# A change to a kernel

A Trainium2 kernel in raw Bass. Each change is traced through the code before it is run; then its result is given, and at the end why.

## The inputs

From the reference program:

~~~python
kernel_name = 'mk_gnn_ffn_d1_gnn_r8_1ae234'
~~~

The reference program's inputs, by name, type and shape:

~~~text
x: float32 [6250, 512]
src: int32 [100000]
dst: int32 [100000]
edge_attr_8: float32 [100000, 8]
L0_gnn_Wq: float32 [512, 512]
L0_gnn_bq: float32 [512]
L0_gnn_Wk: float32 [512, 512]
L0_gnn_bk: float32 [512]
L0_gnn_Wv: float32 [512, 512]
L0_gnn_bv: float32 [512]
L0_gnn_Wo: float32 [512, 512]
L0_gnn_bo: float32 [512]
L0_ffn_Wa: float32 [3, 160, 160]
L0_ffn_ba: float32 [3, 160]
L0_ffn_Ws: float32 [3, 160, 160]
L0_ffn_bs: float32 [3, 160]
~~~

## The kernel

This version passes the check below. Parts that the changes do not touch are left out, as marked.

~~~python
import concourse.bass as bass
from concourse import mybir
from contextlib import ExitStack
class Queue:
    def __init__(self, eng):
        self.eng, self.reached = eng, {}
    def wait_ge(self, sem, value):
        if value > self.reached.get(sem.name, 0):
            self.eng.wait_ge(sem, value)
            self.reached[sem.name] = value
def build(nc, x, src, dst, attr, wq, bq, wk, bk, wv, bv, wo, bo, waT, ba, wsT, bs, out):
    f32, i32 = mybir.dt.float32, mybir.dt.int32
    bf16, u16 = mybir.dt.bfloat16, mybir.dt.uint16
    ALU, ACT, AX = mybir.AluOpType, mybir.ActivationFunctionType, mybir.AxisListType
    N, E, D = 6250, 100000, 512
    W = 49
    TS = 782
    T = 832
    NB = T // 16
    NH = T // 8
    REC = 10
    YW = 520
    BIG = 1.0e30
    rows_of = [min(128, N - 128 * w) for w in range(W)]
    FULL = 127 * TS
# ... lines 26 to 32 stand in the diff
    ctx = ExitStack()
    with ctx:
        def sb(name, shape, dt):
            return ctx.enter_context(nc.sbuf_tensor(name, shape, dt))
        def dram(name, shape, dt):
            return nc.dram_tensor(name, shape, dt, kind="Internal").ap()
        def sem(name):
            return ctx.enter_context(nc.semaphore(name))
        def sems(name, n):
            return [sem(f"{name}{i}") for i in range(n)]
        Qd = dram("q_scratch", (W * 128, D), f32)
        Kd = dram("k_scratch", (N, D), f32)
        Vd = dram("v_scratch", (N, YW), f32)
        recd = dram("rec_scratch", (128 * T, REC), f32)
        loTd = dram("lo_rows", (TS * 128,), bf16)
        srcTd = dram("src_rows", (TS * 128,), u16)
# ... lines 49 to 52 left out
        R1 = sb("R1", [128, W * YW], f32)
        R2 = sb("R2", [128, T * REC], f32)
        R3 = sb("R3", [128, TS * REC], f32)
        rowR = sb("rowR", [128, 2, 2048], bf16)
        ident = sb("ident", [128, 128], f32)
        iotaF = sb("iotaF", [128, 128], f32)
# ... lines 59 to 67 left out
        one1 = sb("one1", [128, 1], f32)
        PS = ctx.enter_context(nc.psum_tensor("banks", [128, 8 * 512], f32))
        BK = [PS[:, 512 * i:512 * i + 512] for i in range(8)]
        def carve(base, start=0):
            at = [start]
            def take(n, dt=f32):
                words = n if dt in (f32, i32) else (n + 1) // 2
                v = base[:, at[0]:at[0] + words]
                at[0] += words
                assert at[0] <= base.shape[1], (base.name, at[0])
                return v if dt == f32 else v.bitcast(dt)
            return take
        def bcast_last(ap, n, m):
            return ap.rearrange("p (t a) -> p t a", a=1).broadcast_to([128, n, m])
        a = carve(R1)
        iotaI = a(128).bitcast(i32)
        pI = a(1).bitcast(i32)
        a(3)
        low = a(128)
        upp = a(128)
        onesf = a(128)
        W3 = [a(2048).rearrange("p (c n) -> p c n", c=4) for _ in range(3)]
        Bs = a(1536, bf16)
        ar = carve(R2)
        Bt = [ar(3 * 48, bf16).rearrange("p (r n) -> p r n", r=3) for _ in range(2)]
        Bf = [ar(48) for _ in range(2)]
        Br = [ar(48) for _ in range(2)]
        srcI = a(TS).bitcast(i32)
        dstI = a(TS).bitcast(i32)
        tI = a(TS).bitcast(i32)
# ... lines 98 to 103 stand in the diff
        at8 = R2[:, 0:TS * 8]
        loF = rec[:, :, 8]
        stl = a(7 * 128, bf16).rearrange("p (c n) -> p c n", c=7)
        stu = a(7 * 128, u16).rearrange("p (c n) -> p c n", c=7)
        f_ = carve(fw)
        W0 = f_(320)
        W0b = W0.bitcast(bf16)[:, 0:320]
        W1a = f_(192)
        W1s = f_(192)
        W1b = f_(320)
        W2t = f_(12)
        b01 = f_(6)
# ... lines 116 to 123 stand in the diff
        GB = a2(8 * W).rearrange("p (t n) -> p t n", n=W)
        rank = a2(2 * 8).rearrange("p (a t) -> p a t", a=2)
        psel = a2(2 * 8).rearrange("p (a t) -> p a t", a=2)
        sm = [a2(8) for _ in range(6)]
        ridx = small[:, 64:96].bitcast(i32).rearrange("p (a t) -> p a t", a=4)
        scr = [a2(128) for _ in range(2)]
        xin = [ar(512) for _ in range(3)]
        xT = [a2(512).rearrange("p (c n) -> p c n", c=4) for _ in range(2)]
        stg = [a2(512), a2(512), a2(YW)]
        stV = stg[2].rearrange("p (h d) -> p h d", d=65)
        rowsS = [ar(1024, u16) for _ in range(3)]
        rowsL = [rowR[:, i // 2, 1024 * (i % 2):1024 * (i % 2) + 1024] for i in range(4)]
        st6 = small[:, 0:12].rearrange("p (a n) -> p a n", a=2)
        mv = small[:, 12:16].rearrange("p (a n) -> p a n", a=2)
# ... lines 138 to 149 left out
        GK = (1, 2, 6)
        s_iota = sem("s_iota")
        s_cv = sem("s_cv")
# ... lines 153 to 155 left out
        s_edge = sem("s_edge")
        s_bias = sem("s_bias")
        s_tr, s_trv, s_rows = sem("s_tr"), sem("s_trv"), sem("s_rows")
        s_fwz, s_fw = sem("s_fwz"), sem("s_fw")
        s_bl, s_bv, s_brow = sem("s_bl"), sem("s_bv"), sem("s_brow")
        s_hv, s_habs, s_ha, s_hp, s_hist = sem("s_hv"), sem("s_habs"), sem("s_ha"), sem("s_hp"), sem("s_hist")
        s_x = sems("s_xin", 3)
        s_ln, s_lnq, s_lnd = sem("s_ln"), sem("s_lnq"), sem("s_lnd")
        s_pt, s_xT, s_pj, s_stv = sem("s_pt"), sem("s_xT"), sem("s_pj"), sem("s_stv")
        s_st = sems("s_st", 3)
        s_htot, s_hcopy = sem("s_htot"), sem("s_hcopy")
        s_wid, s_widr = sem("s_wid"), sem("s_widr")
        s_rl, s_rs = sems("s_rl", 4), sems("s_rs", 3)
        s_ab, s_sh, s_at = sem("s_ab"), sem("s_sh"), sem("s_at")
# ... lines 170 to 179 stand in the diff
            unit_s[c, 0] = first
            first += 1
            if c % 8 < 7:
                unit_s[c, 1] = first
                first += 1
        assert first >= UNITS
        sc_at = [16 * sum(chn[i] for i in range(c % 4, c + 1, 4)) for c in range(NCH)]
        rank_at = [sum(chn[:c + 1]) for c in range(NCH)]
        def pv_unit(u):
            return divmod(u, 4)
        Qall = R1[:, 0:W * 512].rearrange("p (w n) -> p w n", n=512)
        L = R3[:, 0:T * 8].rearrange("p (b t h) -> p b t h", h=8, t=16)
        recS = R2[:, :].rearrange("p (b t r) -> p b t r", t=16, r=REC)
        recT = R2[:, :].rearrange("p (t r) -> p t r", r=REC)
        cw = carve(small, 1792)
        Wp = [cw(320, bf16) for _ in range(3)]
        Wr = cw(320)
        sel = [cw(36, bf16).rearrange("p (i j f) -> p i j f", i=3, j=3) for _ in range(3)]
# ... lines 198 to 209 left out
        b = carve(R2)
        KR = 16
        Kr = [b(1024) for _ in range(KR // 2)]
        ohT = [small[:, 1024 * i:1024 * i + 1024].rearrange("p (t n) -> p t n", n=128) for i in range(2)]
        c5 = carve(R3, T * 8)
        Lr = [c5(128).rearrange("p (t h) -> p t h", h=8) for _ in range(2)]
        ZB = c5(2 * 180).rearrange("p (k n) -> p k n", k=2)
        sfr = [c5(130, bf16) for _ in range(2)]
# ... lines 218 to 229 left out
        b7 = carve(R2)
        VR = 16
        s_v2 = s_k + sems("s_v2", VR - KR // 2)
        v_base = [16 * T // (KR // 2) if i < KR // 2 else 0 for i in range(VR)]
        Vr = [b7(YW) for _ in range(VR)]
        ohTb = [small[:, 2048 + 512 * i:2560 + 512 * i].bitcast(bf16).rearrange("p (t n) -> p t n", n=128) for i in range(2)]
        EZ = c5(248)
        Yall = R1[:, :].rearrange("p (w n) -> p w n", n=YW)
        YB = [PS[:, 0:1024], PS[:, 1024:2048], PS[:, 2048:3072]]
# ... lines 239 to 248 left out
        d = carve(R2)
        e_ = carve(R3)
# ... lines 251 to 253 left out
        xr = [d(512) for _ in range(XR)]
        yn = [d(512) for _ in range(2)]
        yT = [d_(512).rearrange("p (c n) -> p c n", c=4) for d_ in (d, d, e_, e_)]
        xn = [e_(512) for _ in range(4)]
        h1 = [e_(512) for _ in range(3)]
        h2 = [e_(512) for _ in range(3)]
        FT = e_(512, bf16)
        sc = [e_(192) for _ in range(SR)]
        yd = [e_(16) for _ in range(2)]
# ... lines 263 to 278 left out
        def _(e):
            q = Queue(e)
            q.wait_ge(s_z, 1)
            for p0, p1 in ((0, 112), (112, 127)):
                e.dma_start(srcI[p0:p1, :], src[p0 * TS:p1 * TS].rearrange("(p t) -> p t", t=TS)).then_inc(s_src, 16)
            e.dma_start(srcI[127:128, 0:TAIL], src[FULL:E].rearrange("(p t) -> p t", p=1)).then_inc(s_src, 16)
            q.wait_ge(s_z, 2)
            for p0, p1 in ((0, 112), (112, 127)):
                e.dma_start(dstI[p0:p1, :], dst[p0 * TS:p1 * TS].rearrange("(p t) -> p t", t=TS)).then_inc(s_dst, 16)
            e.dma_start(dstI[127:128, 0:TAIL], dst[FULL:E].rearrange("(p t) -> p t", p=1)).then_inc(s_dst, 16)
            q.wait_ge(s_iota, 3)
            for p0, p1 in ((0, 112), (112, 127)):
                e.dma_start(at8[p0:p1, :], attr[p0 * TS:p1 * TS, :].rearrange("(p t) h -> p (t h)", t=TS)).then_inc(s_attr, 16)
            e.dma_start(at8[127:128, 0:TAIL * 8], attr[FULL:E, :].rearrange("(p t) h -> p (t h)", p=1)).then_inc(s_attr, 16)
            for n, w_ in enumerate((wq, wk, wv)):
                e.dma_start(W3[n], w_.rearrange("(c p) n -> p c n", p=128)).then_inc(s_wqkv, 16)
            q.wait_ge(s_trv, 14)
            for st, dd in ((stl, loTd), (stu, srcTd)):
                e.dma_start(dd[0:768 * 128].rearrange("(c p n) -> p c n", p=128, n=128), st[:, 0:6, :]).then_inc(s_rows, 16)
                e.dma_start(dd[768 * 128:TS * 128].rearrange("(p n) -> p n", n=128), st[0:14, 6, :]).then_inc(s_rows, 16)
# ... lines 299 to 320 left out
            for i, b_ in enumerate((bq, bk, bv)):
# ... lines 322 to 324 left out
            e.dma_start(recd.rearrange("(p a n) r -> p a (n r)", p=128, n=32),
                        defT.rearrange("p (a n) -> p a n", a=1).broadcast_to([128, T // 32, 32 * REC])).then_inc(s_def, 16)
# ... lines 327 to 329 left out
            for pi_, (wT, bb) in enumerate(((waT, ba), (wsT, bs))):
                for k_, r_ in enumerate((0, 1, 35, 36)):
                    wload(W0[k_:k_ + 1, 128 * pi_:128 * pi_ + 128], wT[0, r_:r_ + 1, 0:128])
                    wload(W0[k_:k_ + 1, 256 + 32 * pi_:288 + 32 * pi_], wT[0, r_:r_ + 1, 128:160])
# ... lines 334 to 343 left out
                wload(b2r[:, 2 * pi_:2 * pi_ + 2], bb[2:3, 100:102].broadcast_to([128, 2]))
# ... lines 345 to 352 left out
            for k_ in range(NCH):
                if k_ in unit_h:
                    unit(unit_h[k_])
# ... lines 356 to 358 left out
            e.dma_start(widr[:, :], widd[0:T].rearrange("(a t) -> a t", a=1).broadcast_to([8, T])).then_inc(s_widr, 16)
            def s_rows_of(c):
                n = chn[c]
# ... lines 362 to 364 left out
                e.dma_start(rowsL[c % 4][:, 0:128 * n], loTd[1024 * c:1024 * c + 128 * n]
                            .rearrange("(a n) -> a n", a=1).broadcast_to([128, 128 * n])).then_inc(s_rl[c % 4], 16)
                if c >= 3:
                    q.wait_ge(s_rank, rank_at[c - 3])
                e.dma_start(rowsS[c % 3][:, 0:128 * n], srcTd[1024 * c:1024 * c + 128 * n]
                            .rearrange("(a n) -> a n", a=1).broadcast_to([128, 128 * n])).then_inc(s_rs[c % 3], 16)
# ... lines 371 to 384 left out
            q.wait_ge(s_rank, TS)
            e.dma_start(R2[:, :], recd.rearrange("(p t) r -> p (t r)", p=128)).then_inc(s_rec, 16)
# ... lines 387 to 390 left out
            def rows2(b_):
                e.dma_start(rowR[:, b_ % 2, :], loSd[2048 * b_:2048 * b_ + 2048]
                            .rearrange("(a n) -> a n", a=1).broadcast_to([128, 2048])).then_inc(s_r[b_ % 2], 16)
            def flags(b_):
                e.dma_start(sfr[b_ % 2][:, 0:128], sfd[2048 * b_:2048 * b_ + 2048].rearrange("(t a n) -> t a n", a=1, n=128)
                            .broadcast_to([16, 8, 128])).then_inc(s_sf[b_ % 2], 16)
# ... lines 397 to 408 left out
            e.dma_start(tAB[0:8, :, :], endd.rearrange("(a k t) -> a k t", a=1, k=2)[:, :, 0:T].broadcast_to([8, 2, T])).then_inc(s_lfe, 16)
# ... lines 410 to 447 left out
                        f_load(w)
            for w in pair(G - 1):
                f_store(w)
            for g in range(G - 4, G):
                q.wait_ge(s_out[g % 4], 32 * (g // 4) + 16 * len(pair(g)))
        @block.gpsimd
        def _(e):
            q = Queue(e)
            last_rec, last_node = e.alloc_register("last_rec"), e.alloc_register("last_node")
            e.reg_mov(last_rec, 128 * T - 1)
            e.reg_mov(last_node, N - 1)
            e.iota(iotaI, pattern=[[1, 128]], base=0, channel_multiplier=0).then_inc(s_iota, 1)
            e.iota(pI, pattern=[[0, 1]], base=0, channel_multiplier=1).then_inc(s_iota, 1)
            e.memset(R2[:, TAIL * 8:TS * 8], 0.0).then_inc(s_iota, 1)
# ... lines 462 to 474 stand in the diff
                q.wait_ge(s_bias, 1)
                q.wait_ge(s_def, 16)
                q.wait_ge(s_ridx, c + 1)
                for j in range(chn[c]):
                    e.indirect_dma_start(recd, bass.IndirectOffsetOnAxis(ap=ridx[:, c % 4, j:j + 1], axis=0), rec[:, 8 * c + j, :], None,
                                         bounds_check=last_rec, oob_is_err=False).then_inc(s_sc[c % 4], 16)
            q.wait_ge(s_loS, 2)
            q.wait_ge(s_L, 1)
            q.wait_ge(s_wb, 8)
            for i in range(3):
                q.wait_ge(s_st[i], 16 * W)
            q.wait_ge(s_pj, 3 * W)
            q.wait_ge(s_stv, 3 * W)
            for t in range(T):
# ... lines 489 to 493 left out
            e.memset(R1[:, 0:YP * YW], 0.0).then_inc(s_y0p, 1)
# ... lines 495 to 507 left out
        def _(e):
            q = Queue(e)
            def unit(u):
# ... lines 511 to 522 left out
                n = rows_of[w]
                i = 3 * w + m
                bank = BK[4 + i % 2]
                to, of = stg[m][0:n, :], bank[0:n, :]
                if m == 2:
                    to, of = stV[0:n, :, 0:64], of.rearrange("p (h d) -> p h d", d=64)
                q.wait_ge(s_pj, i + 1)
                q.wait_ge(s_st[i % 3], 16 * (i // 3))
                e.activation(to, of, ACT.Copy, scale=0.125 if m == 0 else 1.0).then_inc(s_stv, 1)
            def ln_root(w):
                n, k = rows_of[w], w % 2
                q.wait_ge(s_ln, 3 * w + 3)
                e.activation(rs[0:n, k, 1:2], rs[0:n, k, 0:1], ACT.Sqrt).then_inc(s_lnq, 1)
            nabs = 0
            for c in range(NCH + AHEAD):
# ... lines 538 to 555 stand in the diff
                n = chn[c]
                q.wait_ge(s_rl[c % 4], 16 * (c // 4 + 1))
                q.wait_ge(s_sg, c - 2)
                e.activation(AT[c % 3][:, 0:n, :], rowsL[c % 4][:, 0:128 * n].rearrange("p (t n) -> p t n", n=128),
                             ACT.Abs, bias=npidx[:, 0:1]).then_inc(s_at, 1)
                q.wait_ge(s_at, 2 * c + 1)
                e.activation(AT[c % 3][:, 0:n, :], AT[c % 3][:, 0:n, :], ACT.Relu, bias=one1[:, 0:1], scale=-1.0).then_inc(s_at, 1)
            s_at_of(0)
            s_at_of(1)
            for c in range(NCH):
                if c + 2 < NCH:
                    s_at_of(c + 2)
                for k in range(2):
                    if (c, k) in unit_s:
                        unit(unit_s[c, k])
            q.wait_ge(s_pj, 3 * W)
            q.wait_ge(s_psel, NCH)
            q.wait_ge(s_rank, TS)
# ... lines 574 to 588 left out
            def one_hot_T(h_):
# ... lines 590 to 598 left out
                e.activation(ohT[h_ % 2], rowR[:, b_ % 2, 1024 * (h_ % 2):1024 * (h_ % 2) + 1024].rearrange("p (t n) -> p t n", n=128),
                             ACT.Abs, bias=npidx[:, 0:1]).then_inc(s_oh, 1)
                q.wait_ge(s_oh, 2 * h_ + 1)
                e.activation(ohT[h_ % 2], ohT[h_ % 2], ACT.Relu, bias=one1[:, 0:1], scale=-1.0).then_inc(s_oh, 1)
            def clear_some(i):
                zz = iotaF[:, 0:120].rearrange("p (a n) -> p a n", a=1).broadcast_to([128, 13, 120])
                w0 = YP + 3 * i
                q.wait_ge(s_q1, T)
                e.activation(R1[:, w0 * YW:(w0 + 3) * YW].rearrange("p (a n) -> p a n", n=120), zz, ACT.Copy, scale=0.0).then_inc(s_y0a, 1)
# ... lines 608 to 629 left out
            def p2_pva(t):
# ... lines 631 to 633 left out
                for h in range(HA2, 8):
                    ins = e.activation(heads(Vr[t % VR], h, h + 1), heads(Vr[t % VR], h, h + 1), ACT.Copy, scale=ph[:, h:h + 1])
                ins.then_inc(s_pva, 1)
# ... lines 637 to 653 left out
            def f_FT(g):
                FB = BK[3].bitcast(bf16)
                for i, w in enumerate(pair(g)):
# ... lines 657 to 662 left out
                    ins = e.copy(o, v)
                ins.then_inc(s_FT, 1)
            def f_h1r(g):
                C = 256 * len(pair(g))
                for k_, m_ in enumerate((128, 128, 64)):
                    q.wait_ge(s_h1, 3 * g + k_ + 1)
                    q.wait_ge(s_h2, 3 * g)
                    e.activation(h1[k_][0:m_, 0:C], BK[4 + k_][0:m_, 0:C], ACT.Relu, bias=b01[0:m_, k_:k_ + 1]).then_inc(s_h1r, 1)
            def f_h2r(g, k_):
                C = 256 * len(pair(g))
                m_ = 64 if k_ == 2 else 128
                q.wait_ge(s_h2, 3 * g + k_ + 1)
                q.wait_ge(s_h3, g)
                e.activation(h2[k_][0:m_, 0:C], BK[4 + k_][0:m_, 0:C], ACT.Relu, bias=b01[0:m_, 3 + k_:4 + k_]).then_inc(s_h2r, 1)
# ... lines 677 to 706 left out
        def _(e):
            q = Queue(e)
            nv = 0
            e.memset(srcI[:, TAIL:TS], 8191).then_inc(s_z, 1)
            e.memset(dstI[:, TAIL:TS], 0).then_inc(s_z, 1)
            q.wait_ge(s_iota, 1)
            e.tensor_copy(iotaF[:, :], iotaI).then_inc(s_cv, 1)
# ... lines 714 to 716 left out
            e.tensor_scalar(ident[:, :], iotaF[:, :], pidx[:, 0:1], None, ALU.is_equal).then_inc(s_cv, 1)
            e.tensor_scalar(low, iotaF[:, :], pidx[:, 0:1], None, ALU.is_lt).then_inc(s_cv, 1)
            e.tensor_scalar(upp, iotaF[:, :], pidx[:, 0:1], None, ALU.is_gt).then_inc(s_cv, 1)
            e.memset(onesf, 1.0).then_inc(s_cv, 1)
            e.memset(ones[:, :], 1.0).then_inc(s_cv, 1)
            e.tensor_scalar(npidx[:, :], pidx[:, 0:1], -1.0, None, ALU.mult).then_inc(s_cv, 1)
            e.memset(one1[:, :], 1.0).then_inc(s_cv, 1)
            for t_ in (W1a, W1s, W1b, W2t, b01, b2r):
                e.memset(t_, 0.0).then_inc(s_fwz, 1)
            q.wait_ge(s_src, 48)
            e.tensor_copy(srcF, srcI).then_inc(s_v, 1)
            e.tensor_scalar(tI, srcI, 7, None, ALU.logical_shift_right).then_inc(s_v, 1)
            nv += 2
            q.wait_ge(s_v, nv)
            e.tensor_copy(hiF, tI).then_inc(s_edge, 1)
            q.wait_ge(s_edge, 1)
            e.scalar_tensor_tensor(rec[:, :, 8:9].rearrange("p t a -> p (t a)"), hiF, -128.0, srcF, ALU.mult, ALU.add).then_inc(s_edge, 1)
# ... lines 734 to 739 stand in the diff
                n = min(128, TS - 128 * c)
                q.wait_ge(s_tr, 2 * c + 2)
                e.tensor_copy(stl[0:n, c, :], BK[c % 2][0:n, 0:128]).then_inc(s_trv, 1)
                e.tensor_copy(stu[0:n, c, :], BK[c % 2][0:n, 128:256]).then_inc(s_trv, 1)
            def ln_stats(w):
                n, xt, k = rows_of[w], xin[w % 3], w % 2
                q.wait_ge(s_x[w % 3], 16 * (w // 3 + 1))
                e.bn_stats(st6[0:n, k, :], xt[0:n, :]).then_inc(s_ln, 1)
                q.wait_ge(s_ln, 3 * w + 1)
                e.bn_aggr(mv[0:n, k, :], st6[0:n, k, :]).then_inc(s_ln, 1)
                q.wait_ge(s_ln, 3 * w + 2)
                e.tensor_scalar(rs[0:n, k, 0:1], mv[0:n, k, 1:2], 1e-5, None, ALU.add).then_inc(s_ln, 1)
            def ln_out(w):
                nonlocal nv
# ... lines 754 to 758 left out
                e.tensor_scalar(xt[0:n, :], xt[0:n, :], mv[0:n, k, 0:1], rs[0:n, k, 0:1], ALU.subtract, ALU.mult).then_inc(s_lnd, 1)
            def unit(u):
                if u >= UNITS:
                    return
                w, part = pv_unit(u)
                if part == 0 and w + 1 < W:
                    ln_stats(w + 1)
                if part == 1 and w + 1 < W:
                    ln_out(w + 1)
            def split_bias(k, n, bf, br, bt):
                e.tensor_copy(bt[0:32, 0, 0:n], bf[0:32, 0:n]).then_inc(s_bv, 1)
                q.wait_ge(s_bv, 4 * k + 1)
                e.tensor_tensor(br[0:32, 0:n], bf[0:32, 0:n], bt[0:32, 0, 0:n], ALU.subtract).then_inc(s_bv, 1)
                q.wait_ge(s_bv, 4 * k + 2)
                e.tensor_copy(bt[0:32, 1, 0:n], br[0:32, 0:n]).then_inc(s_bv, 1)
# ... lines 774 to 792 stand in the diff
                    split_bias(0, 48, Bf[0], Br[0], Bt[0])
# ... lines 794 to 803 stand in the diff
            q.wait_ge(s_hist, NCH)
            e.tensor_copy(sHt, BK[0][:, 0:W]).then_inc(s_hcopy, 1)
            e.memset(z0, 0.0).then_inc(s_v, 1)
            nv += 1
            q.wait_ge(s_htot, 2)
            e.tensor_scalar(sC, BK[1][:, 64:64 + W], 127.0, None, ALU.add).then_inc(s_v, 1)
            nv += 1
            q.wait_ge(s_v, nv)
            e.tensor_copy(sTi, sC).then_inc(s_v, 1)
            nv += 1
            q.wait_ge(s_v, nv)
            e.tensor_scalar(sTi, sTi, 7, None, ALU.logical_shift_right).then_inc(s_v, 1)
            nv += 1
            q.wait_ge(s_v, nv)
# ... lines 818 to 826 left out
            e.scalar_tensor_tensor(Cs[2][:, :, 8], sC, 128.0, BK[1][:, 0:W], ALU.mult, ALU.add).then_inc(s_hcopy, 1)
# ... lines 828 to 837 left out
            e.tensor_tensor(wC, sInc.rearrange("p (a n) -> p a n", a=1).broadcast_to([128, 7, W]),
                            bcast_last(wF, 7, W), ALU.is_le).then_inc(s_v, 1)
# ... lines 840 to 845 left out
            def s_ab_of(c):
                q.wait_ge(s_sh, c - NR + 1)
                q.wait_ge(s_psel, c - NR + 1)
                build_A(c, s_ab)
                build_B(c, s_ab)
            def s_scan_of(c):
                nonlocal nv
                n = chn[c]
# ... lines 854 to 864 left out
                q.wait_ge(s_v, k9)
                q.wait_ge(s_sg, c - 2)
                e.tensor_tensor_scan(Cs[c % 3].rearrange("p n t -> p (n t)"), keep9.rearrange("p n t -> p (n t)"), bank, 0.0,
                                     ALU.mult, ALU.add).then_inc(s_scan, 1)
            def s_rank_of(c, j):
                t = 8 * c + j
                q.wait_ge(s_rs[c % 3], 16 * (c // 3 + 1))
                q.wait_ge(s_place, 7 * (c - 2) + 2)
                q.wait_ge(s_rank, t - 1)
                e.scalar_tensor_tensor(scr[j % 2], rowsS[c % 3][:, 128 * j:128 * j + 128], srcF[:, t:t + 1], low,
                                       ALU.is_equal, ALU.mult, accum_out=rank[:, c % 2, j:j + 1]).then_inc(s_rank, 1)
            def place(c, i):
                n, k = chn[c], c % 2
                pf, pi, af, bf_, av = sm[0][:, 0:n], sm[1].bitcast(i32)[:, 0:n], sm[2][:, 0:n], sm[3][:, 0:n], sm[4][:, 0:n]
# ... lines 879 to 886 stand in the diff
                elif i == 2:
                    q.wait_ge(s_psel, c + 1)
                    q.wait_ge(s_rank, rank_at[c])
                    q.wait_ge(s_ridx, c)
                    e.tensor_tensor(pf, psel[:, k, 0:n], rank[:, k, 0:n], ALU.add).then_inc(s_place, 1)
                elif i == 3:
                    q.wait_ge(s_place, 7 * c + 2)
                    e.tensor_copy(pi, pf).then_inc(s_place, 1)
                elif i == 4:
                    q.wait_ge(s_place, 7 * c + 3)
                    e.tensor_scalar(pi, pi, 7, None, ALU.logical_shift_right).then_inc(s_place, 1)
                elif i == 5:
                    q.wait_ge(s_place, 7 * c + 4)
                    e.tensor_copy(af, pi).then_inc(s_place, 1)
                elif i == 6:
                    q.wait_ge(s_place, 7 * c + 5)
                    e.scalar_tensor_tensor(bf_, af, -128.0, pf, ALU.mult, ALU.add).then_inc(s_place, 1)
                elif i == 7:
                    q.wait_ge(s_place, 7 * c + 6)
                    e.tensor_tensor(av, af, inv[:, 8 * c:8 * c + n], ALU.add).then_inc(s_place, 1)
                else:
                    q.wait_ge(s_place, 7 * c + 7)
                    if c >= 4:
                        q.wait_ge(s_sc[c % 4], sc_at[c - 4])
                    e.scalar_tensor_tensor(ridx[:, c % 4, 0:n], bf_, float(T), av, ALU.mult, ALU.add).then_inc(s_ridx, 1)
# ... lines 912 to 915 left out
            for c in range(NCH + 1):
# ... lines 917 to 922 left out
                for j in range(9):
                    if c >= 1:
                        place(c - 1, j)
                    if c < NCH and j < chn[c]:
# ... lines 927 to 932 left out
            q.wait_ge(s_rank, TS)
# ... lines 934 to 944 left out
            for i in range(3):
# ... lines 946 to 948 left out
                e.tensor_copy(sel[i][0:4, i, :, :], ident[0:4, 0:4].rearrange("p (a f) -> p a f", a=1).broadcast_to([4, 3, 4])).then_inc(s_wb, 1)
# ... lines 950 to 957 left out
            for c, n in enumerate(tn):
# ... lines 959 to 963 left out
                e.tensor_tensor(sfb[0:n, c, 1:128], loT[0:n, c, 1:128], loT[0:n, c, 0:127], ALU.is_equal).then_inc(s_v, 1)
# ... lines 965 to 968 left out
                e.tensor_scalar(sfb[0:n, c, :], sfb[0:n, c, :], -1.0, BIG, ALU.add, ALU.mult).then_inc(s_sfb, 1)
            win = wins(e, "dw")
            def p1_pr(i):
                q.wait_ge(s_q1, 2 * i + 2)
                q.wait_ge(s_k[i % (KR // 2)], 32 * (i // (KR // 2) + 1))
                e.tensor_tensor(Kr[i % (KR // 2)], QB[i % 3], Kr[i % (KR // 2)], ALU.mult).then_inc(s_pr, 1)
# ... lines 975 to 996 left out
            def tile_flags(i):
                lf, ll = tAB[0:8, 0, :], tAB[0:8, 1, :]
                if i == 0:
                    q.wait_ge(s_lfe, 80)
                    q.wait_ge(s_widr, 32)
                    e.tensor_tensor(alone[0:8, :], lf, ll, ALU.is_equal).then_inc(s_flag, 1)
                elif i == 1:
                    e.tensor_tensor(pens[2][0:8, 1:T], widr[:, 1:T], widr[:, 0:T - 1], ALU.is_equal).then_inc(s_flag, 1)
                elif i == 2:
                    e.tensor_tensor(cont[0:8, 1:T], lf[:, 1:T], ll[:, 0:T - 1], ALU.is_equal).then_inc(s_flag, 1)
                elif i == 3:
                    q.wait_ge(s_flag, 3)
                    e.tensor_tensor(cont[0:8, 1:T], cont[0:8, 1:T], pens[2][0:8, 1:T], ALU.mult).then_inc(s_flag, 1)
                elif i == 4:
                    q.wait_ge(s_flag, 4)
                    e.tensor_tensor(pens[1][0:8, 1:T], cont[0:8, 1:T], alone[0:8, 0:T - 1], ALU.mult).then_inc(s_flag, 1)
                elif i == 5:
                    e.tensor_tensor(pens[2][0:8, 0:T - 1], cont[0:8, 1:T], alone[0:8, 1:T], ALU.mult).then_inc(s_flag, 1)
                elif i == 6:
                    e.tensor_scalar(pens[0][0:8, 1:T], cont[0:8, 1:T], -1.0, BIG, ALU.add, ALU.mult).then_inc(s_flag, 1)
# ... lines 1017 to 1020 left out
                elif i == 8:
                    q.wait_ge(s_flag, 9)
                    e.tensor_scalar(pens[1][0:8, :], pens[1][0:8, :], -1.0, BIG, ALU.add, ALU.mult).then_inc(s_flag, 1)
                else:
                    e.tensor_scalar(pens[2][0:8, :], pens[2][0:8, :], -1.0, BIG, ALU.add, ALU.mult).then_inc(s_flag, 1)
# ... lines 1026 to 1045 left out
            def p2_ohT(h_):
# ... lines 1047 to 1051 left out
                e.tensor_scalar(ohTb[i], rowR[:, b_ % 2, 1024 * i:1024 * i + 1024].rearrange("p (t n) -> p t n", n=128),
                                pidx[:, 0:1], None, ALU.is_equal).then_inc(s_oT, 1)
# ... lines 1054 to 1092 left out
            def p2_pv(t):
# ... lines 1094 to 1096 left out
                e.tensor_tensor(heads(Vr[t % VR], 0, HA2), heads(Vr[t % VR], 0, HA2),
                                ph[:, 0:HA2].rearrange("p (h a) -> p h a", a=1).broadcast_to([128, HA2, 65]), ALU.mult).then_inc(s_pvv, 1)
# ... lines 1099 to 1128 left out
            e.tensor_scalar(w16, iotaF[:, 0:16].rearrange("p (a n) -> p a n", a=1).broadcast_to([128, 4, 16]), -1.0, 16.0, ALU.mult, ALU.add).then_inc(s_ftz, 1)
            nfy = 0
            def f_y(w):
# ... lines 1132 to 1143 left out
                e.tensor_tensor(yn[k][0:n, :].rearrange("p (h d) -> p h d", h=8), y[:, :, 0:64],
                                s[0:n, 8:16].rearrange("p (h a) -> p h a", a=1).broadcast_to([n, 8, 64]), ALU.mult).then_inc(s_yn, 1)
# ... lines 1146 to 1164 left out
            def f_feats(ws):
                nonlocal nv
                lo_, hi_ = ws[0], len(ws)
                def views(w):
# ... lines 1169 to 1172 left out
                    fb, frb = [v.rearrange("p q (a f) -> p q a f", a=1).broadcast_to([n, 2, 3, 4]) for v in (fv, fr)]
# ... lines 1174 to 1181 left out
                for w in ws:
# ... lines 1183 to 1187 left out
                    e.tensor_scalar(xn[w % 4][0:n, :], xr[w % XR][0:n, :], mv[0:n, k, 0:1], rs[0:n, k, 0:1], ALU.subtract, ALU.mult).then_inc(s_xn, 1)
                for w in ws:
# ... lines 1190 to 1192 left out
                    e.scalar_tensor_tensor(s[0:n, 32:96].rearrange("p (a n) -> p a n", a=4), xo[0:n, 16:80].rearrange("p (a n) -> p a n", a=4), 0.5,
                                           w16[0:n, :, :], ALU.is_gt, ALU.mult).then_inc(s_fl, 1)
# ... lines 1195 to 1201 left out
                for w in ws:
                    n, s, xo, fv, fr, fb, frb, Gs = views(w)
                    e.tensor_copy(fv[:, :, 2:4], xo[0:n, 105:107].rearrange("p (a f) -> p a f", a=1).broadcast_to([n, 2, 2])).then_inc(s_fl, 1)
                for w in ws:
                    n, s, xo, fv, fr, fb, frb, Gs = views(w)
                    q.wait_ge(s_fl, at_(3, w))
                    e.tensor_scalar(s[0:n, 100:104], s[0:n, 96:100], -1.0, 16.0, ALU.mult, ALU.add).then_inc(s_fl, 1)
                for w in ws:
                    n, s, xo, fv, fr, fb, frb, Gs = views(w)
                    q.wait_ge(s_fl, at_(2, w))
                    e.tensor_tensor(s[0:n, 115:116], s[0:n, 112:113], s[0:n, 113:114], ALU.mult).then_inc(s_fl, 1)
                for w in ws:
                    n, s, xo, fv, fr, fb, frb, Gs = views(w)
                    q.wait_ge(s_fl, at_(5, w))
                    e.scalar_tensor_tensor(fv[:, :, 0:2].rearrange("p q f -> p f q"), s[0:n, 96:100].rearrange("p (f q) -> p f q", f=2), 0.0,
                                           s[0:n, 100:104].rearrange("p (f q) -> p f q", f=2), ALU.is_gt, ALU.mult).then_inc(s_fl, 1)
# ... lines 1218 to 1221 left out
                for w in ws:
                    n, s, xo, fv, fr, fb, frb, Gs = views(w)
                    q.wait_ge(s_fl, at_(8, w))
                    e.tensor_tensor(s[0:n, 116:117], s[0:n, 119:120], s[0:n, 114:115], ALU.mult).then_inc(s_fl, 1)
# ... lines 1226 to 1229 left out
                for w in ws:
                    n, s, xo, fv, fr, fb, frb, Gs = views(w)
                    q.wait_ge(s_fl, at_(10, w))
                    e.tensor_scalar(s[0:n, 118:119], s[0:n, 117:118], 2.0, None, ALU.mult).then_inc(s_gates, 1)
# ... lines 1234 to 1250 left out
            def f_posts(g):
# ... lines 1252 to 1258 left out
                for i, w in enumerate(ws):
# ... lines 1260 to 1262 left out
                    e.tensor_tensor(r4, BK[7][0:n, 8 * i:8 * i + 8].rearrange("p (q c) -> p q c", q=2),
                                    b2r[0:n, :].rearrange("p (a c) -> p a c", a=1).broadcast_to([n, 2, 4]), ALU.add).then_inc(s_fz, 1)
                for i, w in enumerate(ws):
                    n, s, r4 = views(i, w)
                    q.wait_ge(s_fz, base + i + 1)
                    e.tensor_scalar(r4[:, :, 2:4], r4[:, :, 2:4], s[0:n, 116:117], None, ALU.mult).then_inc(s_fz, 1)
                for i, w in enumerate(ws):
                    n, s, r4 = views(i, w)
                    q.wait_ge(s_fz, base + m + i + 1)
                    e.scalar_tensor_tensor(r4[:, :, 0:2], r4[:, :, 0:2], s[0:n, 115:116], r4[:, :, 2:4], ALU.mult, ALU.add).then_inc(s_fz, 1)
                for i, w in enumerate(ws):
# ... lines 1274 to 1276 left out
                for i, w in enumerate(ws):
# ... lines 1278 to 1280 left out
                for h_ in range(2):
                    for i, w in enumerate(ws):
                        n, s, r4 = views(i, w)
                        q.wait_ge(s_fz, base + 4 * m + i + 1)
                        e.tensor_scalar(s[0:n, 16 * h_:16 * h_ + 16], iotaF[0:n, 0:16], r4[:, h_, 0:1], s[0:n, 118:119],
                                        ALU.is_equal, ALU.mult).then_inc(s_fz, 1)
                for i, w in enumerate(ws):
                    n, s, r4 = views(i, w)
                    e.tensor_scalar(s[0:n, 32:33], r4[:, 1, 1:2], 0.5, s[0:n, 117:118], ALU.is_gt, ALU.mult).then_inc(s_fz, 1)
                nfz = base + 8 * m
                for i, w in enumerate(ws):
# ... lines 1292 to 1318 left out
        def _(e):
            q = Queue(e)
            for c in range(7):
                n = min(128, TS - 128 * c)
                q.wait_ge(s_edge, 2)
# ... lines 1324 to 1327 left out
            def unit(u):
# ... lines 1329 to 1332 left out
                if part == 0:
                    q.wait_ge(s_lnd, w + 1)
                    q.wait_ge(s_xT, w)
                    for c in range(4):
                        ins = e.transpose(BK[3][:, 128 * c:128 * c + n], xin[w % 3][0:n, 128 * c:128 * c + 128], ident[0:n, 0:n])
                    ins.then_inc(s_pt, 1)
                    return
                m = part - 1
                i = 3 * w + m
                bank = BK[4 + i % 2]
                q.wait_ge(s_xT, w + 1)
                q.wait_ge(s_wqkv, 48)
                q.wait_ge(s_stv, i - 1)
                for c in range(4):
                    e.matmul(bank[0:n, :], xT[w % 2][:, c, 0:n], W3[m][:, c, :], start=(c == 0), stop=False)
                q.wait_ge(s_cv, 7)
                q.wait_ge(s_brow, 12 * 16)
                e.matmul(bank[0:n, :], ones[0:3, 0:n], Bs[0:3, 512 * m:512 * m + 512], start=False, stop=True).then_inc(s_pj, 1)
            q.wait_ge(s_trv, 14)
            for k_ in range(NCH):
                q.wait_ge(s_hv, hv_at[k_])
# ... lines 1354 to 1360 stand in the diff
                    unit(unit_h[k_])
            q.wait_ge(s_hcopy, 1)
            e.matmul(BK[1][:, 0:W], upp, sHt, start=True, stop=True).then_inc(s_htot, 1)
            e.matmul(BK[1][:, 64:64 + W], onesf, sHt, start=True, stop=True).then_inc(s_htot, 1)
            def s_sh_of(c):
                n = chn[c]
                q.wait_ge(s_ab, 2 * c + 2)
# ... lines 1368 to 1374 stand in the diff
                q.wait_ge(s_scan, c + 1)
                q.wait_ge(s_psel, c - 2)
                q.wait_ge(s_wid, 1)
                for j in range(chn[c]):
                    ins = e.matmul(BK[GK[c % 3]][:, j * W:(j + 1) * W], AT[c % 3][:, j, :], Cs[c % 3][:, :, j], start=True, stop=True)
                ins.then_inc(s_sg, 1)
            s_sh_of(0)
            s_sh_of(1)
            s_g_of(0)
            for c in range(NCH):
                if c + 2 < NCH:
                    s_sh_of(c + 2)
                unit(unit_s[c, 0])
                if c + 1 < NCH:
# ... lines 1389 to 1400 left out
            for c, n in enumerate(tn):
# ... lines 1402 to 1430 left out
            for k in range(2):
                for t in range(16):
                    ins = e.matmul(PS[0:8, 1024 * k + 64 * t:1024 * k + 64 * t + NB], ident[:, 8 * t:8 * t + 8], ZB[:, k, 0:NB], start=True, stop=True)
                ins.then_inc(s_zm, 1)
            q.wait_ge(s_z0, 4)
            q.wait_ge(s_car, 2)
            for t in range(16):
                ins = e.matmul(BK[4][:, 0:2 * NB], EZ[0:8, 120 - 8 * t:248 - 8 * t], tAB[0:8, :, :].rearrange("p k (b t) -> p k b t", t=16)[:, :, :, t],
                               start=(t == 0), stop=(t == 15))
            ins.then_inc(s_zm, 1)
# ... lines 1441 to 1443 left out
            def p2_oh(h_):
# ... lines 1445 to 1448 left out
                for j in range(8):
                    ins = e.transpose(bank[:, 128 * j:128 * j + 128], ohTb[h_ % 2][:, j, :], identb)
                ins.then_inc(s_tv, 1)
            def p2_yt(t):
# ... lines 1453 to 1458 left out
                for i in range(2):
                    ins = e.matmul(YB[t % 3][:, 512 * i:512 * i + 260], o, Vr[t % VR][:, 260 * i:260 * i + 260], start=True, stop=True)
                ins.then_inc(s_yt, 1)
# ... lines 1462 to 1473 left out
            def f_yT(w, c0=0, c1=4):
# ... lines 1475 to 1477 left out
                for c in range(c0, c1):
                    ins = e.transpose(BK[0][:, 128 * c:128 * c + n], yn[k][0:n, 128 * c:128 * c + 128], ident[0:n, 0:n])
                if c1 == 4:
                    ins.then_inc(s_ft, 1)
# ... lines 1482 to 1492 left out
            def f_fq(g):
                FB = BK[3].bitcast(bf16)
                ws = pair(g)
                for i, w in enumerate(ws):
# ... lines 1497 to 1499 left out
                    for h_ in range(2):
                        ins = e.transpose(FB[0:36, 256 * i + 128 * h_:256 * i + 128 * h_ + n], parts_of(w)[0:n, 36 * h_:36 * h_ + 36], identb[0:n, 0:n])
                ins.then_inc(s_fq, 1)
            def f_h1(g, k_):
                C = 256 * len(pair(g))
                c0, m_ = ((0, 128), (128, 128), (256, 64))[k_]
                q.wait_ge(s_FT, g + 1)
                q.wait_ge(s_h2r, 3 * (g - 1) + k_ + 1)
                e.matmul(BK[4 + k_][0:m_, 0:C], W0b[0:36, c0:c0 + m_], FT[0:36, 0:C], start=True, stop=True).then_inc(s_h1, 1)
            def f_h2(g, k_):
                C = 256 * len(pair(g))
                terms = (((W1a[:, 0:128], 0, 128), (W1b[0:64, 0:128], 2, 64)),
                         ((W1s[:, 0:128], 1, 128), (W1b[0:64, 128:256], 2, 64)),
                         ((W1a[:, 128:192], 0, 128), (W1s[:, 128:192], 1, 128), (W1b[0:64, 256:320], 2, 64)))[k_]
                m_ = 64 if k_ == 2 else 128
                q.wait_ge(s_h1r, 3 * g + 3)
                for i, (lw, hi_, kk) in enumerate(terms):
                    ins = e.matmul(BK[4 + k_][0:m_, 0:C], lw, h1[hi_][0:kk, 0:C], start=(i == 0), stop=(i == len(terms) - 1))
                ins.then_inc(s_h2, 1)
            def f_out(g, parts=(0, 1, 2, 3)):
                ws = pair(g)
                for i, w in enumerate(ws):
                    n = rows_of[w]
                    for h_ in range(2):
# ... lines 1524 to 1528 left out
                        for k_, kk in enumerate((128, 128, 64)):
                            ins = e.matmul(BK[7][0:n, 8 * i + 4 * h_:8 * i + 4 * h_ + 4], h2[k_][0:kk, c0:c0 + n],
                                           W2t[0:kk, 4 * k_:4 * k_ + 4], start=(k_ == 0), stop=(k_ == 2))
                        if 2 * i + h_ == 2 * len(ws) - 1:
                            ins.then_inc(s_h3, 1)
# ... lines 1534 to 1581 left out
def kernel(**inputs):
# ... lines 1583 to 1595 left out
    for i, (shape, dtype) in enumerate(_OUTS):
# ... lines 1597 to 1600 left out
~~~

## The check

Each version is built for the chip and then run in the instruction-level simulator with its race detector on. The run must end, and the outputs must be finite and agree with the reference within bounds. A version can fail by a data race, a semaphore race, a deadlock, NaN or inf, wrong values, a read of memory that it has not written, or a refusal by the build. The simulator fills memory that was never written with NaN and refuses most reads of bytes that still belong to an earlier tile.

## Change 1, to the kernel above

~~~diff
--- before.py
+++ after.py
@@ -26,7 +26,7 @@
     TAIL = E - FULL
     NCH = (TS + 7) // 8
     chn = [min(8, TS - 8 * c) for c in range(NCH)]
-    NR = 6
+    NR = 8
     AHEAD = 4
     UNITS = 4 * W
     tn = [min(128, T - 128 * c) for c in range(7)]
@@ -98,6 +98,9 @@
         srcF = a(TS)
         hiF = a(TS)
         inv = a(TS)
+        lo16 = srcI[:, 0:TS // 2].bitcast(bf16)
+        hi16 = srcI[:, TS // 2:TS].bitcast(bf16)
+        ioX = tI[:, 0:128].bitcast(bf16).rearrange("p (g n r) -> p g n r", g=1, r=2)
         nlo0 = loS[:, 0:TS]
         rec = R3[:, :].rearrange("p (t r) -> p t r", r=REC)
         defT = rowR[:, 1, 1024:1024 + 64 * REC].bitcast(f32)
@@ -116,8 +119,9 @@
         b2r = f_(4)
         boS = f_(512, bf16)
         a2 = carve(R1, 6144 + 4 + 512 + 768 + 6 * TS + 2 * 448)
-        Abf = [a2(8 * 128, bf16).rearrange("p (t n) -> p t n", n=128) for _ in range(NR)]
-        Bbf = [a2(8 * W, bf16).rearrange("p (t n) -> p t n", n=W) for _ in range(NR)]
+        ab = carve(R2, TS * 8)
+        Abf = [(a2 if i < 6 else ab)(8 * 128, bf16).rearrange("p (g n r) -> p g n r", n=128, r=2) for i in range(NR)]
+        Bbf = [(a2 if i < 6 else ab)(8 * W, bf16).rearrange("p (g n r) -> p g n r", n=W, r=2) for i in range(NR)]
         AT = [a2(8 * 128).rearrange("p (t n) -> p t n", n=128) for _ in range(3)]
         Cs = [a2(W * 9).rearrange("p (n t) -> p n t", t=9) for _ in range(3)]
         keep9 = a2(W * 9).rearrange("p (n t) -> p n t", t=9)
@@ -170,10 +174,10 @@
         s_carry, s_scan, s_sg, s_rank = sem("s_carry"), sem("s_scan"), sem("s_sg"), sem("s_rank")
         s_place, s_psel, s_ridx = sem("s_place"), sem("s_psel"), sem("s_ridx")
         s_sc = sems("s_sc", 4)
-        hv_at = [sum((i % 3 != 2) + (i % 5 != 1) for i in range(c + 1)) for c in range(NCH)]
-        ha_at = [sum(i % 3 == 2 for i in range(c + 1)) for c in range(NCH)]
-        hp_at = [sum(i % 5 == 1 for i in range(c + 1)) for c in range(NCH)]
-        unit_h = {k: i for i, k in enumerate(range(18, NCH, 4))}
+        hv_at = [sum((i % 6 != 2) + (i % 10 != 1) for i in range(c + 1)) for c in range(NCH)]
+        ha_at = [sum(i % 6 == 2 for i in range(c + 1)) for c in range(NCH)]
+        hp_at = [sum(i % 10 == 1 for i in range(c + 1)) for c in range(NCH)]
+        unit_h = {k: i for i, k in enumerate(range(32, NCH, 4))}
         first = len(unit_h)
         unit_s = {}
         for c in range(NCH):
@@ -462,13 +466,13 @@
             e.memset(defT, 0.0).then_inc(s_iota, 1)
             q.wait_ge(s_iota, 4)
             e.memset(defT.rearrange("p (t r) -> p t r", r=REC)[:, :, 8:9], -1.0).then_inc(s_iota, 1)
-            for c in range(1, NCH, 5):
+            for c in range(1, NCH, 10):
                 n = chn[c]
                 q.wait_ge(s_edge, 1)
                 q.wait_ge(s_cv, 1)
                 q.wait_ge(s_hist, c - NR + 1)
                 for j in range(n):
-                    ins = e.tensor_scalar(Bbf[c % NR][:, j, :], iotaF[:, 0:W], hiF[:, 8 * c + j:8 * c + j + 1], None, ALU.is_equal)
+                    ins = e.tensor_scalar(Bbf[c % NR][:, j // 2, :, j % 2], iotaF[:, 0:W], hiF[:, 8 * c + j:8 * c + j + 1], None, ALU.is_equal)
                 ins.then_inc(s_hp, 1)
             e.iota(wI, pattern=[[128, 7]], base=0, channel_multiplier=1).then_inc(s_iota, 1)
             for c in range(NCH):
@@ -538,18 +542,18 @@
                 if c == 9:
                     q.wait_ge(s_attr, 48)
                     e.copy(rec[:, :, 0:8], at8.rearrange("p (t h) -> p t h", h=8)).then_inc(s_bias, 1)
-                if c == 20:
+                if c == 32:
                     ln_root(0)
-                if c < NCH and c % 3 == 2:
+                if c < NCH and c % 6 == 2:
                     n = chn[c]
                     q.wait_ge(s_edge, 4)
                     q.wait_ge(s_cv, 9)
                     q.wait_ge(s_hist, c - NR + 1)
                     for j in range(n):
-                        e.activation(Abf[c % NR][:, j, :], iotaF[:, :], ACT.Abs, bias=nlo0[:, 8 * c + j:8 * c + j + 1]).then_inc(s_habs, 1)
+                        e.activation(Abf[c % NR][:, j // 2, :, j % 2], iotaF[:, :], ACT.Abs, bias=nlo0[:, 8 * c + j:8 * c + j + 1]).then_inc(s_habs, 1)
                     nabs += n
                     q.wait_ge(s_habs, nabs)
-                    e.activation(Abf[c % NR][:, 0:n, :], Abf[c % NR][:, 0:n, :], ACT.Relu, bias=one1[:, 0:1], scale=-1.0).then_inc(s_ha, 1)
+                    e.activation(Abf[c % NR][:, 0:n // 2, :, :], Abf[c % NR][:, 0:n // 2, :, :], ACT.Relu, bias=one1[:, 0:1], scale=-1.0).then_inc(s_ha, 1)
                 if c - AHEAD in unit_h:
                     unit(unit_h[c - AHEAD])
             def s_at_of(c):
@@ -734,6 +738,9 @@
             e.tensor_scalar(inv, hiF, 48.5, 1048576.0, ALU.is_gt, ALU.mult).then_inc(s_edge, 1)
             q.wait_ge(s_edge, 2)
             e.tensor_scalar(nlo0, rec[:, :, 8:9].rearrange("p t a -> p (t a)"), -1.0, None, ALU.mult).then_inc(s_edge, 1)
+            e.tensor_copy(lo16, rec[:, :, 8:9].rearrange("p t a -> p (t a)")).then_inc(s_edge, 1)
+            e.tensor_copy(hi16, hiF).then_inc(s_edge, 1)
+            e.tensor_copy(ioX, iotaF[:, :].rearrange("p (g n r) -> p g n r", g=1, r=1).broadcast_to([128, 1, 128, 2])).then_inc(s_edge, 1)
             q.wait_ge(s_dst, 48)
             e.tensor_copy(rec[:, :, 9:10].bitcast(i32), dstI.rearrange("p (t a) -> p t a", a=1)).then_inc(s_edge, 1)
             for c in range(7):
@@ -774,19 +781,17 @@
                 q.wait_ge(s_bv, 4 * k + 3)
                 e.tensor_tensor(bt[0:32, 2, 0:n], br[0:32, 0:n], bt[0:32, 1, 0:n], ALU.subtract).then_inc(s_bv, 1)
             def build_A(c, sm_):
-                n = chn[c]
-                lo_c = rec[:, 8 * c:8 * c + n, 8:9].broadcast_to([128, n, 128])
-                io = iotaF[:, :].rearrange("p (a n) -> p a n", a=1).broadcast_to([128, n, 128])
-                e.tensor_tensor(Abf[c % NR][:, 0:n, :], lo_c, io, ALU.is_equal).then_inc(sm_, 1)
+                g = chn[c] // 2
+                lo_c = lo16[:, 8 * c:8 * c + 2 * g].rearrange("p (g a r) -> p g a r", a=1, r=2).broadcast_to([128, g, 128, 2])
+                e.tensor_tensor(Abf[c % NR][:, 0:g, :, :], lo_c, ioX.broadcast_to([128, g, 128, 2]), ALU.is_equal).then_inc(sm_, 1)
             def build_B(c, sm_):
-                n = chn[c]
-                hi_c = bcast_last(hiF[:, 8 * c:8 * c + n], n, W)
-                io2 = iotaF[:, 0:W].rearrange("p (a n) -> p a n", a=1).broadcast_to([128, n, W])
-                e.tensor_tensor(Bbf[c % NR][:, 0:n, :], hi_c, io2, ALU.is_equal).then_inc(sm_, 1)
+                g = chn[c] // 2
+                hi_c = hi16[:, 8 * c:8 * c + 2 * g].rearrange("p (g a r) -> p g a r", a=1, r=2).broadcast_to([128, g, W, 2])
+                e.tensor_tensor(Bbf[c % NR][:, 0:g, :, :], hi_c, ioX[:, :, 0:W, :].broadcast_to([128, g, W, 2]), ALU.is_equal).then_inc(sm_, 1)
             for c in range(NCH + AHEAD):
                 if c == 12:
                     e.memset(stV[:, :, 64:65], 1.0).then_inc(s_cv, 1)
-                if c == 20:
+                if c == 32:
                     ln_stats(0)
                     ln_out(0)
                     q.wait_ge(s_bl, 64)
@@ -794,10 +799,10 @@
                     split_bias(1, 16, Bf[1], Br[1], Bt[1])
                 if c < NCH:
                     q.wait_ge(s_hist, c - NR + 1)
-                    if c % 3 != 2:
-                        q.wait_ge(s_edge, 2)
+                    q.wait_ge(s_edge, 7)
+                    if c % 6 != 2:
                         build_A(c, s_hv)
-                    if c % 5 != 1:
+                    if c % 10 != 1:
                         build_B(c, s_hv)
                 if c - AHEAD in unit_h:
                     unit(unit_h[c - AHEAD])
@@ -879,8 +884,9 @@
                 if i == 0:
                     q.wait_ge(s_sg, c + 1)
                     q.wait_ge(s_psel, c)
-                    e.tensor_tensor(GB[:, 0:n, :], BK[GK[c % 3]][:, 0:n * W].rearrange("p (t n) -> p t n", n=W),
-                                    Bbf[c % NR][:, 0:n, :], ALU.mult).then_inc(s_place, 1)
+                    e.tensor_tensor(GB[:, 0:n, :].rearrange("p (g r) n -> p g r n", r=2),
+                                    BK[GK[c % 3]][:, 0:n * W].rearrange("p (g r n) -> p g r n", n=W, r=2),
+                                    Bbf[c % NR][:, 0:n // 2, :, :].rearrange("p g n r -> p g r n"), ALU.mult).then_inc(s_place, 1)
                 elif i == 1:
                     q.wait_ge(s_place, 7 * c + 1)
                     e.tensor_reduce(psel[:, k, 0:n], GB[:, 0:n, :], AX.X, ALU.add).then_inc(s_psel, 1)
@@ -1354,7 +1360,7 @@
                 q.wait_ge(s_ha, ha_at[k_])
                 q.wait_ge(s_hp, hp_at[k_])
                 for j in range(chn[k_]):
-                    ins = e.matmul(BK[0][:, 0:W], Abf[k_ % NR][:, j, :], Bbf[k_ % NR][:, j, :],
+                    ins = e.matmul(BK[0][:, 0:W], Abf[k_ % NR][:, j // 2, :, j % 2], Bbf[k_ % NR][:, j // 2, :, j % 2],
                                    start=(k_ == 0 and j == 0), stop=(k_ == NCH - 1 and j == chn[k_] - 1))
                 ins.then_inc(s_hist, 1)
                 if k_ in unit_h:
@@ -1368,7 +1374,7 @@
                 q.wait_ge(s_scan, c - 1)
                 for j in range(n):
                     ins = e.matmul(BK[HB[c % 2]][:, 0:W * 9].rearrange("p (n t) -> p n t", t=9)[:, :, j + 1],
-                                   Abf[c % NR][:, j, :], Bbf[c % NR][:, j, :], start=True, stop=True)
+                                   Abf[c % NR][:, j // 2, :, j % 2], Bbf[c % NR][:, j // 2, :, j % 2], start=True, stop=True)
                 ins.then_inc(s_sh, 1)
             def s_g_of(c):
                 q.wait_ge(s_at, 2 * c + 2)
~~~

### Trace

1. The diff in order.
 - `NR` goes from 6 to 8.
 - `lo16`, `hi16` are placed over `srcI` and `ioX` over `tI`, all bf16.
 - `Abf`/`Bbf` get layout (g, n, r) with r=2. Slots 6 and 7 come from `ab = carve(R2, TS * 8)`.
 - `hv_at`, `ha_at`, `hp_at` use moduli 6 and 10. `unit_h` starts at 32.
 - GpSimd builds B every tenth chunk. ScalarE builds A for c%6==2 and runs `ln_root(0)` at c==32.
 - VectorE adds three copies on `s_edge`. `build_A`/`build_B` are rewritten, `ln_stats(0)` moves to c==32, and the builder waits for `s_edge` 7.
 - `place` step 0 and both matmul loops index by (j//2, j%2).

2. Shapes. NCH = 789//8 = 98, and `chn` is 8 except chn[97] = 782-776 = 6. Every count is even, so g is 4 or 3 and `chn[c] // 2` loses no column. `8*128` bf16 elements give g=4, n=128, r=2; `8*W` = 392 gives g=4, n=49, r=2. Element (j, n) sits at [j//2, n, j%2] for every writer printed: GpSimd, ScalarE, and VectorE through the (g a r) view, where column 8c+2g+r lands at r. Both matmul readers use the same index.

3. Space. Each A slot is 512 words and each B slot 196. R1 still holds six of each, so every later `a2` offset is unchanged. In R2, slots 6 and 7 take 2*512+2*196 = 1416 words, from 6256 to 7672, under 8320.

4. Does anything else live in R2 6256..7672 at that time? `at8` ends at 6256, and the memset `R2[:, TAIL * 8:TS * 8]` ends there too. The printed `ar` pieces are Bt/Bf/Br 336, xin 1536 and rowsS 1536 words, ending at 3408. Lines 138 to 149 are left out and could carve more, but 2848 words would be needed to reach the slots. No printed line collides.

5. When is R2 overwritten? `e.dma_start(R2[:, :], recd...)` follows `q.wait_ge(s_rank, TS)`. The last place multiply, chunk 97, slot 97%8 = 1, is in R1. The last slot-7 chunk is 95 and the last slot-6 chunk is 94. Is `Bbf[7]` for chunk 95 read before the load? `place(95, 0)` runs in iteration 96 of VectorE's loop, and `s_rank_of(97, j)` waits `s_place >= 7*95+2`, which comes after that multiply. So `s_rank` = 782 already implies chunk 95's multiply completed. The matmuls of chunk 95 completed before `s_sg` 96, which that multiply waited for. The load is ordered behind both slots by printed lines alone.

6. New bf16 tables. `lo16` is 391 words = 782 elements and so is `hi16`; together they cover `srcI`. The readers of `srcI` are the `srcF` copy and the shift, both on `s_v`, and `q.wait_ge(s_v, nv)` with nv=2 precedes everything later. `ioX` overwrites tI[0:128]; its reader, the `hiF` copy, raised `s_edge` to 1, and VectorE waited for 1. Sources: rec column 8 is complete at `s_edge` 2, waited before `nlo0`; `hiF` is complete at 1. `iotaF` carries `s_cv` 1; VectorE's own wait for it would stand in left-out lines 714 to 716, before `ident` reads the same bytes.

7. `s_edge` values: hiF 1, column 8 2, inv 3, nlo0 4, lo16 5, hi16 6, ioX 7, dst column 8. The builder's `q.wait_ge(s_edge, 7)` is exactly through `ioX`. ScalarE's 4 still means `nlo0`, the tensor engine's 2 still means column 8, and GpSimd's 1 still means `hiF`. The dst copy moved from 5 to 8. Does a printed wait for 5 exist? None. The scatter is gated by `s_ridx`, raised by the same VectorE queue, which is strict FIFO, much later. A left-out wait for 5 cannot be excluded.

8. The old `s_edge` wait sat only under A. The new one is above both builds, so `hi16` and `ioX` are also covered for B, including c=2, where only B is built on VectorE.

9. Values. Low parts are 0..127, high parts 0..48 with padding 8191>>7 = 63, and ids 0..127: all exact in bf16, so `is_equal` gives exact 0/1. Padding 63 matches no column below 49.

10. Operand legality. `lo_c` is [2,g],[0,128],[1,2] after the partition dim: three dims. `tensor_tensor` carries three 3-D patterns beside the channel count, as the Trainium skill's page on DVE scalar operands states. In `place`, PSUM is [98,g],[49,2],[1,49] and B is [98,g],[1,2],[2,49]: three dims, and one input only is in PSUM. Matmul operands have step 2 and start at 2-byte addresses, which suits bf16 by the SBUF page's element alignment rule.

11. Slot reuse in the histogram. At c=8, `s_hist >= 1`: chunk 0 consumed. At c=50 (c%6==2, ScalarE), `s_hist >= 43`: chunk 42, slot 2, is consumed. At c=97, `>= 90`: chunk 89, slot 1. Chunk 31 on GpSimd waits 24, so chunk 23 is consumed. Counts: k=2 gives hv_at = 2+1+1 = 4 (chunk 1 lacks B, chunk 2 lacks A), ha_at 1, hp_at 1, which match the builders.

12. Slot reuse in the second pass. `s_ab_of` waits `s_sh` and `s_psel` at c-7, so chunk c-8's matmul and place multiply are finished. Its lead is in lines 912 to 922, left out. A lead written through `NR` would keep the same distance from these waits; a fixed lead only gets slacker.

13. Units. `range(32, 98, 4)` has 17 entries, 32 to 96. The second pass adds 98+86 = 184 (c%8==7 occurs 12 times). Then `first` = 201 >= 196, so the assert holds. The last key 96 is served at c=100, inside range(102).

14. Could the later start deadlock? Tensor unit 0 at k=32 waits `s_lnd` 1, which VectorE gives at c==32 after ScalarE's `ln_root(0)` at c==32. Chunk 32 itself is built after these. ScalarE's last earlier build, c=26, needs `s_hist` 19, before any unit. At k=36, unit 1 waits `s_xT` 1 and `s_brow`; the `split_bias` calls were at c==32, and VectorE's c=36 build needs only `s_hist` 29. No cycle.

15. The boundary between phases now falls after unit 16, part 0 of w=4, rather than after a whole window. VectorE's unit 16 runs `ln_stats(5)`, needing x tile 5 in slot 2. Its loader body is left out; the slot was free after w=2's transposes, unit 8. `ln_out(5)` is unit 17 on VectorE and ScalarE serves its own unit 17 after `s_at_of(2)`, whose `s_sg` wait is 0. The printed lines show no cycle.

16. Weighing. No printed line leads to a race, refusal or wrong value. The riskiest new accesses are slots 6 and 7 in R2, closed by the `s_place` wait in `s_rank_of` before `s_rank` reaches TS. What remains is left-out code: another tenant of R2 or `srcI`, or a stall at the shifted unit boundary. The forecast is a pass.

Verdict before the run: it passes the check (chance of passing: 84 in 100).

### Result

The version passed the check. It also gave the right result on a Trainium2 chip.

## Why change 1 passed

A near version failed with a data race:

~~~text
RaceCondition: Single-core race (core 0)
WRITE(R1) without proper synchronization with prior op WRITE(R1) which is Pool instruction #11, but this WRITE is only synchronized with Pool instructions through #7.
Prior Instruction I-1586 :  PL TensorScalarPtr wait:S[s_cv]>=1 out=[dt.bfloat16@R1_set+27052:[[50960, 128], [2, 49]]] in=[dt.float32@iotaF_set:[[128, 128], [1, 49]], dt.float32@R1_set+10564:[[25480, 128], [1, 1]]] op0=AluOpType.is_equal reverse0=False op1=AluOpType.bypass reverse1=False apply_transpose=False is_tensor_scalar_addr=False is_scalar_tensor_tensor=False is_tensor_tensor_scan=False negate_second_output=False 
[cut]
~~~

From that version to this one:

~~~diff
--- before.py
+++ after.py
@@ -99,4 +99,7 @@
         hiF = a(TS)
         inv = a(TS)
+        lo16 = srcI[:, 0:TS // 2].bitcast(bf16)
+        hi16 = srcI[:, TS // 2:TS].bitcast(bf16)
+        ioX = tI[:, 0:128].bitcast(bf16).rearrange("p (g n r) -> p g n r", g=1, r=2)
         nlo0 = loS[:, 0:TS]
         rec = R3[:, :].rearrange("p (t r) -> p t r", r=REC)
@@ -106,8 +109,4 @@
         stl = a(7 * 128, bf16).rearrange("p (c n) -> p c n", c=7)
         stu = a(7 * 128, u16).rearrange("p (c n) -> p c n", c=7)
-        lo16 = a(TS, bf16)
-        hi16 = a(TS, bf16)
-        ioX = a(2 * 128, bf16).rearrange("p (g n r) -> p g n r", g=1, r=2)
-        R1_build = 8324 + 2 * (TS // 2) + 128
         f_ = carve(fw)
         W0 = f_(320)
@@ -120,7 +119,8 @@
         b2r = f_(4)
         boS = f_(512, bf16)
-        a2 = carve(R1, R1_build)
-        Abf = [a2(8 * 128, bf16).rearrange("p (g n r) -> p g n r", n=128, r=2) for _ in range(NR)]
-        Bbf = [a2(8 * W, bf16).rearrange("p (g n r) -> p g n r", n=W, r=2) for _ in range(NR)]
+        a2 = carve(R1, 6144 + 4 + 512 + 768 + 6 * TS + 2 * 448)
+        ab = carve(R2, TS * 8)
+        Abf = [(a2 if i < 6 else ab)(8 * 128, bf16).rearrange("p (g n r) -> p g n r", n=128, r=2) for i in range(NR)]
+        Bbf = [(a2 if i < 6 else ab)(8 * W, bf16).rearrange("p (g n r) -> p g n r", n=W, r=2) for i in range(NR)]
         AT = [a2(8 * 128).rearrange("p (t n) -> p t n", n=128) for _ in range(3)]
         Cs = [a2(W * 9).rearrange("p (n t) -> p n t", t=9) for _ in range(3)]
~~~

The easiest place to break is storage: the three bf16 tables and two more slots must not cover live bytes. `a` fills R1 up to word 13016, where `stu` ends. The passing `a2` starts exactly there (6144+4+512+768+6\*782+2\*448 = 13016). The tables take no new words: `lo16`/`hi16` lie on `srcI` and `ioX` on `tI`, whose printed readers finish before VectorE's `s_v` and `s_edge` waits. Slots 6 and 7 go to R2 words 6256 to 7672.

The near version put the tables above `stu` (`hi16` at words 13407 to 13798) but began `a2` at `R1_build` = 8324+782+128 = 9234. After eight A slots, `Bbf[1]` begins at 9234+4096+196 = 13526, inside `hi16`. The message agrees: bf16 offset 27052 is word 13526, and input 10564 is `hiF` column 8, chunk 1. The Pool build waits for `s_edge` 1 and `s_cv` 1, while the `hi16` copy waits for no Pool build. The message does not name the second write; that copy is the likely one. Its A slots, words 9234 to 13330, also covered all of `srcF`, `hiF`, `inv`, `stl` and `stu`, and parts of `tI` and `lo16` (not run to a value check). The rule, that unordered writes to the same bytes race, comes from the message; the overlap comes from the code. In the passing version `Bbf[1]` starts at word 16284, over no table.

The trace in hindsight. The forecast was right. Step 6 decides the table placement: it names the readers of `srcI` and `tI` and the waits behind them. Step 3 keeps the base, saying "every later `a2` offset is unchanged", but does not add up that 13016 is where `stu` ends, the sum the near version got wrong. Steps 4, 6, 7, 12, 14 and 15 leaned partly on unprinted lines: other tenants of R2, VectorE's wait for `iotaF`, a wait for `s_edge` 5, the lead of the second pass, the loader and unit bodies. The pass settles these for this program. Step 16 ranks slots 6 and 7 in R2 as riskiest; the near run points at R1 and the tables.

To carry over. When tables or ring slots are added to a hand-carved buffer, add up where the earlier carve ends and compare it with the start of the next one. For tables laid over old inputs, list the last reader of those bytes and the wait before the overwrite.
